# A change to a kernel

A Trainium2 kernel in raw Bass. Each change is traced through the code before it is run; then its result is given, and at the end why.

## The inputs

The reference program's inputs, by name, type and shape:

~~~text
x: float32 [4, 512, 128]
ctx_1024: float32 [4, 77, 128]
itok_BxS_0_1023: int32 [4, 512]
itok_BxS2_0_2047: int32 [4, 77]
mask_Bx1xSxS2_if1: int32 [4, 1, 512, 77]
L0_xattn_W_out: float32 [128, 128]
L0_xattn_b_out: float32 [128]
L0_ffn_W1: float32 [8, 128, 512]
L0_ffn_b1: float32 [8, 512]
L0_ffn_W2: float32 [8, 512, 128]
L0_ffn_b2: float32 [8, 128]
L0_ffn_Wr: float32 [128, 8]
L0_ffn_br: float32 [8]
L1_xattn_W_q: float32 [128, 128]
L1_xattn_b_q: float32 [128]
L1_xattn_W_k: float32 [128, 128]
L1_xattn_b_k: float32 [128]
L1_xattn_W_v: float32 [128, 128]
L1_xattn_b_v: float32 [128]
L1_ffn_router_w: float32 [128, 8]
L1_ffn_router_b: float32 [8]
L1_ffn_sw1: float32 [128, 256]
L1_ffn_sb1: float32 [256]
L1_ffn_sw2: float32 [256, 128]
L1_ffn_sb2: float32 [128]
L1_ffn_rw1: float32 [8, 128, 256]
L1_ffn_rb1: float32 [8, 256]
L1_ffn_rw2: float32 [8, 256, 128]
L1_ffn_rb2: float32 [8, 128]
L2_xattn_q1_w: float32 [128, 128]
L2_xattn_q2_w: float32 [128, 128]
L2_xattn_kv1_w: float32 [256, 128]
L2_xattn_kv2_w: float32 [256, 128]
L2_xattn_proj_w: float32 [128, 128]
L2_xattn_proj_b: float32 [128]
L2_xattn_norm_w: float32 [128]
L2_xattn_lambda_1: float32 [1, 16, 1, 1]
L2_xattn_lambda_2: float32 [1, 16, 1, 1]
L2_ffn_Wg: float32 [128, 8]
L2_ffn_bg: float32 [8]
L2_ffn_W1: float32 [8, 128, 512]
L2_ffn_b1: float32 [8, 512]
L2_ffn_W2: float32 [8, 512, 128]
L2_ffn_b2: float32 [8, 128]
L3_xattn_Wqkv: float32 [384, 128]
L3_xattn_Wout: float32 [128, 128]
L3_xattn_b_out: float32 [128]
L3_xattn_Wgate: float32 [128, 128]
L3_xattn_b_gate: float32 [128]
L3_xattn_gamma: float32 [128]
L3_xattn_beta: float32 [128]
L3_ffn_rms_weight: float32 [128]
L3_ffn_gate_w: float32 [8, 128]
L3_ffn_w1: float32 [8, 448, 128]
L3_ffn_w2: float32 [8, 128, 448]
L3_ffn_w3: float32 [8, 448, 128]
~~~

## The kernel

This version passes the check below. Parts that the changes do not touch are left out, as marked.

~~~python
from contextlib import ExitStack
import numpy as np
import concourse.bass as bass
from concourse import mybir
F32 = mybir.dt.float32
F32R = mybir.dt.float32r
I32 = mybir.dt.int32
ALU = mybir.AluOpType
ACT = mybir.ActivationFunctionType
AX = mybir.AxisListType
P = 128
B, S, K, D = 4, 512, 77, 128
NT = B * S // P
TG = S // P
NG = NT // TG
H, HD = 16, D // 16
RG, HR = 4, 4
E = 8
# ... lines 19 to 28 left out
VW = HD + 1
NHM = 3 * (NBLK - 1) + BLOCKS[-1][1]
VB = 12
# ... lines 32 to 57 left out
def build(nc, x_in, par_in, mask_in, w_in, out):
    ctx = ExitStack()
    def sb(name, shape, dt=F32):
        return ctx.enter_context(nc.sbuf_tensor(name, shape, dt))
# ... lines 62 to 69 left out
    def plain_sem(name):
        return ctx.enter_context(nc.semaphore(name))
    roles = {}
    class Signal:
        def __init__(self, role, total):
            sm, base = roles.get(role) or (ctx.enter_context(nc.semaphore(role)), 0)
            self.sem, self.base, self.total = sm, base, total
            roles[role] = (sm, base + total)
        def at(self, n):
            return self.base + n
    def sem(name, total=1):
        return Signal(name, total)
    with ctx:
        X = sb("X", [P, NT, D])
        xn = sb("xn", [P, NT, D])
        x_low = under("x_low", [NT * P])[0]
        xnT = sb("xnT", [P, NT * P])
        x_up = under("x_up", [NT * P])[0]
        qa = sb("qa", [P, NT * P])
        qb = sb("qb", [P, NT * P])
# ... lines 90 to 109 left out
        rstd = sb("rstd", [P, NT])
        vare = sb("vare", [P, NT])
        mhalf = sb("mhalf", [P, NT])
# ... lines 113 to 130 left out
        PS = ctx.enter_context(nc.psum_tensor("PS", [P, 8, 512], F32))
        def pc(name, rows=P):
            at, n = COLUMN[name]
            return par[0:rows, at:at + n]
        ident = pc("ident")
# ... lines 136 to 142 left out
        v_step = plain_sem("vector_step")
# ... lines 144 to 198 left out
        def kv_stage(tag):
# ... lines 200 to 254 left out
                                     bias=pc("L3x_beta")).then_inc(kv_read.sem, 1)
# ... lines 256 to 275 left out
            def vector_keys(v, st):
                for i, w in enumerate(keysW):
                    n = first_k + i
                    src = PS[:, bank(n), 0:B * K]
# ... lines 280 to 292 left out
            def vector_values(v, st):
# ... lines 294 to 302 left out
                for b in range(B):
                    src = (pc("ctx", K) if tag == "L0x" else PS[0:K, bank(n_v), :])[:, b * D:b * D + D]
# ... lines 305 to 308 left out
            def vector_blocks(v, st, which):
                for i in which:
# ... lines 311 to 314 left out
                    if i == 0:
                        nc.vector.tensor_tensor(vfull[:, :, 0:3 * VW].rearrange("p b (n w) -> p b n w", w=VW),
                                                by_block[:, :, 0:3, :], ms[:, :, 0:3, :].to_broadcast([P, B, 3, VW]),
                                                ALU.mult).then_inc(v_step, st.one())
                        v.wait_ge(v_step, st.n)
                    dst = vblk[:, :, VB * i * VW:(VB * i + width) * VW].rearrange("p b (n w) -> p b n w", w=VW)
                    nc.vector.tensor_tensor(dst, by_block[:, :, 0:width, :], ms.to_broadcast([P, B, width, VW]), ALU.mult)\
# ... lines 322 to 326 left out
            if tag == "L3x":
# ... lines 328 to 338 left out
                vector_values(v, st)
                vector_blocks(v, st, (0, 1, 2))
            keys_ready = {"L0x": (kv_read, 1), "L1x": (kv_read, 1), "L2x": (kv_read, 2)}.get(tag)
# ... lines 342 to 348 stand in the diff
            xn_ready = sem("xn", NT)
            xT_psum = sem("xT_psum", NG)
# ... lines 351 to 357 stand in the diff
                            x_ready(v, t)
                            src = X[:, t, :]
                        else:
                            src = xn[:, t, :]
                        if level and second == "rms":
                            nc.vector.scalar_tensor_tensor(fin[:, t % 4, :], src, 1.0, src, ALU.mult, ALU.mult,
                                                                 accum_out=mv[:, t, 1:2]).then_inc(v_step, st.one())
                        else:
                            nc.vector.bn_stats(stats[:, t, :], src).then_inc(v_step, st.one())
                    v.wait_ge(v_step, st.n)
                    if level and second == "rms":
                        nc.vector.tensor_scalar(vare[:, TG * g:TG * g + TG], mv[:, TG * g:TG * g + TG, 1], 1.0 / D,
                                                RMS_EPS, ALU.mult, ALU.add).then_inc(var_ready.sem, 1)
                        return
                    for t in range(TG * g, TG * g + TG):
                        nc.vector.bn_aggr(mv[:, t, :], stats[:, t, :]).then_inc(v_step, st.one())
                    v.wait_ge(v_step, st.n)
# ... lines 375 to 381 stand in the diff
                        if level and second == "rms":
                            ins = nc.vector.tensor_scalar(dst, src, rstd[:, t:t + 1], None, ALU.mult)
                        else:
                            ins = nc.vector.tensor_scalar(dst, src, mv[:, t, 0:1], rstd[:, t:t + 1],
                                                          ALU.subtract, ALU.mult)
                        if level == levels - 1:
# ... lines 388 to 417 stand in the diff
                    route(pe, NG - 1)
            def scalar(a, st):
                for g in range(NG):
# ... lines 421 to 432 stand in the diff
            q_psum = sem("q_psum", n * NG)
            q_used = sem("q_rotated" if tag == "L3x" else "q_copied", n * NG)
            q_ready = sem("q_ready", NG if tag == "L3x" else 0)
            def tensor(pe):
                for g in range(NG):
                    pe.wait_ge(xT_ready.sem, xT_ready.at(g + 1))
                    for s in range(n):
# ... lines 440 to 446 stand in the diff
                    for i in range(n * NG):
                        g, s = i // n, i % n
# ... lines 449 to 470 stand in the diff
            q = [xnT] if tag == "L0x" else [qa, qb]
            scale = {"L0x": float(D) ** -0.5, "L2x": float(HD) ** -0.5, "L3x": 1.0}[tag]
            spread = pc("headsc" if tag == "L3x" else "heads")
            kb_ready = sem("kb_ready", sets * B)
            scores_ready = sem("scores", units)
            scores_used = sem("scores_used", units)
            to_shift = sem("to_shift", 0 if sets == 2 else units)
            shifted = sem("shifted_2" if sets == 2 else "shifted", units)
            exp_ready = sem("exp", units)
            pT_psum = sem("pT_psum", 3 * units)
            pT_ready = sem("pT", 3 * units)
            o_psum = sem("o_psum", units)
            o_used = sem("o_used", units)
# ... lines 484 to 487 left out
            x_done = sem("x_done", NT)
            if tag == "L3x":
# ... lines 490 to 493 left out
            if tag == "L2x":
                ss_ready = sem("square_sum", NT)
                rms_ready = sem("rms", NT)
# ... lines 497 to 503 left out
            def tensor(pe):
                def scores(u):
                    t, s = tile_of(u), u % sets
                    b = t // TG
                    pe.wait_ge(q_ready.sem, q_ready.at(q_per * (b + 1)))
                    pe.wait_ge(kb_ready.sem, kb_ready.at(sets * b + s + 1))
                    if u:
                        pe.wait_ge(scores_used.sem, scores_used.at(u))
                    for r in range(RG):
                        last = nc.tensor.matmul(PS[:, r, 0:HR * K], q[s][:, t * P:t * P + P],
                                                kb[:, s, b % 2, HR * r:HR * r + HR, :], start=True, stop=True)
                    last.then_inc(scores_ready.sem, 1)
                def transposes(u):
                    pe.wait_ge(exp_ready.sem, exp_ready.at(u + 1))
                    for i, blocks in enumerate(groups):
                        n = 3 * u + i
                        if n >= 2:
                            pe.wait_ge(pT_ready.sem, pT_ready.at(n - 1))
                        for j in blocks:
                            w = BLOCKS[j][2]
                            last = nc.tensor.transpose(PS[0:w, 4 + n % 2, (j % 4) * P:(j % 4) * P + P],
                                                       exps_of(u)[:, j * P:j * P + w], ident)
                        last.then_inc(pT_psum.sem, 1)
                def weighted(u):
# ... lines 528 to 530 left out
                    for j, (h0, nh, w) in enumerate(BLOCKS):
# ... lines 532 to 536 left out
                        else:
                            last = nc.tensor.matmul(PS[:, 6, h0 * VW:(h0 + nh) * VW], pT,
                                                    vblk[0:w, b, 3 * j * VW:(3 * j + nh) * VW],
                                                    start=False, stop=j == NBLK - 1)
                    last.then_inc(o_psum.sem, 1)
                def out_transpose(t):
                    pe.wait_ge(o_ready.sem, o_ready.at(t + 1))
                    if t:
                        free = g_in if tag == "L3x" else x_done
                        pe.wait_ge(free.sem, free.at(t))
                    nc.tensor.transpose(PS[:, 7, 0:P], (oc2 if tag == "L2x" else oc)[:, t % 2, :], ident)\
                        .then_inc(oT_psum.sem, 1)
                def out_project(t):
                    pe.wait_ge(oT_ready.sem, oT_ready.at(t + 1))
                    last = nc.tensor.matmul(PS[:, 7, P:2 * P], ocT[:, t % 2, :], pc(f"{tag}_wo"), start=True, stop=True)
                    if tag == "L3x":
                        last = nc.tensor.matmul(PS[:, 7, 2 * P:3 * P], pc("L3x_wo"), ocT[:, t % 2, :],
                                                start=True, stop=True)
                    last.then_inc(y_psum.sem, 1)
                def gate(t):
                    pe.wait_ge(aT_ready.sem, aT_ready.at(t + 1))
                    nc.tensor.matmul(PS[:, 7, 3 * P:4 * P], attT[:, t % 2, :], pc("L3x_wg"), start=True, stop=True)\
                        .then_inc(g_psum.sem, 1)
                read, n_read = kv["all_read"]
                pe.wait_ge(read.sem, read.at(n_read))
# ... lines 562 to 573 stand in the diff
                    if u < units:
                        weighted(u)
                    if done is not None and tag == "L3x":
                        gate(done)
            def vector(v, st):
                def maxima(u):
# ... lines 580 to 582 left out
                    dst = score[:, u % 3, :, :]
                    dst4 = dst.rearrange("p (r h) k -> p r h k", r=RG)
# ... lines 585 to 593 left out
                    else:
                        other, op = pc("tbias")[:, (t % TG) * K:(t % TG) * K + K], ALU.add
# ... lines 596 to 598 left out
                    nc.vector.tensor_reduce(m, dst, AX.X, ALU.max).then_inc(to_shift.sem, 1)
                def normalise(u):
# ... lines 601 to 606 left out
                    if tag == "L2x" and s:
                        nc.vector.tensor_tensor(r, r, lam[:, :], ALU.mult).then_inc(v_step, st.one())
# ... lines 609 to 611 left out
                    if tag != "L2x":
                        nc.vector.tensor_tensor(heads, o[:, :, 0:HD], rb, ALU.mult).then_inc(o_used.sem, 1)
# ... lines 614 to 619 left out
                    second = fin[:, 0, :].rearrange("p (h d) -> p h d", h=H)
# ... lines 621 to 638 left out
                def finish(t):
                    v.wait_ge(y_psum.sem, y_psum.at(t + 1))
                    y, att, xt = PS[:, 7, P:2 * P], fin[:, 2, :], X[:, t, :]
                    nc.vector.tensor_tensor(att, y, pc(f"{tag}_bo"), ALU.add).then_inc(v_step, st.one())
                    if tag != "L3x":
                        v.wait_ge(v_step, st.n)
                        nc.vector.tensor_tensor(xt, xt, att, ALU.add).then_inc(x_done.sem, 1)
# ... lines 646 to 649 left out
                    nc.vector.tensor_tensor(gdiff[:, t % 2, :], att, xn[:, t, :], ALU.subtract).then_inc(v_step, st.one())
                    nc.vector.tensor_tensor(xt, xt, xn[:, t, :], ALU.add).then_inc(v_step, st.one())
# ... lines 652 to 655 left out
                def gate_out(t):
# ... lines 657 to 662 left out
                    nc.vector.tensor_tensor(d, d, g, ALU.mult).then_inc(v_step, st.one())
                    v.wait_ge(v_step, st.n)
                    nc.vector.tensor_tensor(X[:, t, :], X[:, t, :], d, ALU.add).then_inc(x_done.sem, 1)
                if tag == "L2x":
                    nc.vector.tensor_tensor(lam[:, :], pc("L2x_lam1"), pc("L2x_lam2"), ALU.subtract).then_inc(v_step, st.one())
# ... lines 668 to 672 left out
                for u in range(units + sets + (tag == "L3x")):
                    done = after_unit(u) if u < units + sets else None
                    if tag == "L3x" and u >= 2:
                        gate_in(u - 2)
                    if done is not None:
                        if tag == "L2x":
                            root_mean_square(done)
                        evacuate_oT(done)
                    if u + 2 < units:
                        maxima(u + 2)
                    if tag == "L3x" and u >= 2:
                        gate_out(u - 2)
                    if done is not None:
# ... lines 686 to 691 stand in the diff
                    a.wait_ge(ready.sem, ready.at(u + 1))
                    nc.scalar.activation(score[:, u % 3, :, :], score[:, u % 3, :, :], ACT.Exp, scale=scale)\
                        .then_inc(exp_ready.sem, 1)
                exps(0)
                for u in range(units + sets + (tag == "L3x")):
                    if tag == "L3x" and u >= 2:
                        t = u - 2
                        a.wait_ge(g_in.sem, g_in.at(t + 1))
                        nc.scalar.activation(gin[:, t % 2, :], gin[:, t % 2, :], ACT.Exp, scale=-1.0).then_inc(g_exp.sem, 1)
                    if u < units:
                        for i, blocks in enumerate(groups):
# ... lines 703 to 707 left out
                            nc.scalar.activation(hT[:, u % 2, i, 0:full], PS[:, 4 + n % 2, 0:full], ACT.Copy)\
                                .then_inc(*((pT_ready.sem, 1) if full == width else (a_step, st.one())))
                            if full < width:
                                rows = BLOCKS[-1][2]
                                nc.scalar.activation(hT[0:rows, u % 2, i, full:width], PS[0:rows, 4 + n % 2, full:width],
                                                     ACT.Copy).then_inc(pT_ready.sem, 1)
                    if u + 1 < units:
                        exps(u + 1)
            def pool(p, st):
                def spread_keys(b):
                    for s in range(sets):
                        if b >= 2:
                            p.wait_ge(scores_ready.sem, scores_ready.at(sets * TG * (b - 1)))
                        keysT = kv["keysT"][s][:, b * K:b * K + K].unsqueeze(1).to_broadcast([P, H, K])
                        nc.gpsimd.tensor_tensor(kb[:, s, b % 2, :, :], keysT, spread.unsqueeze(2).to_broadcast([P, H, K]),
                                                ALU.mult).then_inc(kb_ready.sem, 1)
                def shift(u):
                    p.wait_ge(to_shift.sem, to_shift.at(u + 1))
                    nc.gpsimd.tensor_tensor(score[:, u % 3, :, :], score[:, u % 3, :, :],
                                            mx[:, u % 3, :].unsqueeze(2).to_broadcast([P, H, K]), ALU.subtract)\
                        .then_inc(shifted.sem, 1)
                keys, n_keys = kv["kT_ready"]
                p.wait_ge(keys.sem, keys.at(n_keys))
                spread_keys(0)
                for t in range(NT):
                    if t % TG == 0 and t // TG + 1 < B:
                        if sets == 2 or t > 0:
                            spread_keys(t // TG + 1)
                    if sets == 1:
# ... lines 737 to 742 stand in the diff
                                                RMS_EPS, ALU.mult, ALU.add).then_inc(p_step, st.one())
# ... lines 744 to 751 stand in the diff
            pT_psum = sem("pT_psum", B)
            pT_ready = sem("pT", B)
            o_psum = sem("o_psum", B)
            x_done = sem("x_done", NT)
            def tensor(pe):
                def scores(b):
                    pe.wait_ge(q_ready.sem, q_ready.at(b + 1))
                    if b >= 2:
                        pe.wait_ge(shifted.sem, shifted.at(b - 1))
                    for j in range(TG):
                        t = TG * b + j
                        last = nc.tensor.matmul(PS[:, b % 2, j * K:j * K + K], qa[:, t * P:t * P + P],
                                                k1T[:, b * K:b * K + K], start=True, stop=True)
                    last.then_inc(scores_ready.sem, 1)
                read, n_read = kv["all_read"]
                pe.wait_ge(read.sem, read.at(n_read))
                scores(0)
                for b in range(B):
# ... lines 770 to 772 left out
                    for j in range(TG):
                        last = nc.tensor.transpose(PS[0:K, 2 + b % 2, j * P:j * P + P], score[:, b % 2, j, :], ident)
                    last.then_inc(pT_psum.sem, 1)
                    pe.wait_ge(pT_ready.sem, pT_ready.at(b + 1))
                    if b >= 2:
                        pe.wait_ge(x_done.sem, x_done.at(TG * (b - 1)))
                    for j in range(TG):
                        last = nc.tensor.matmul(PS[:, 4 + b % 2, j * P:j * P + P], hT[0:K, b % 2, 0, j * P:j * P + P],
                                                v1[:, b, :], start=True, stop=True)
                    last.then_inc(o_psum.sem, 1)
            def vector(v, st):
                def shift(b):
                    v.wait_ge(scores_ready.sem, scores_ready.at(b + 1))
                    ps = PS[:, b % 2, 0:TG * K].rearrange("p (j k) -> p j k", j=TG)
                    m = mx[:, b % 2, 0:TG]
                    nc.vector.tensor_reduce(m, ps, AX.X, ALU.max).then_inc(v_step, st.one())
                    v.wait_ge(v_step, st.n)
                    nc.vector.tensor_tensor(score[:, b % 2, 0:TG, :], ps, m.unsqueeze(2).to_broadcast([P, TG, K]),
                                            ALU.subtract).then_inc(shifted.sem, 1)
                shift(0)
                for b in range(B):
                    if b + 1 < B:
                        shift(b + 1)
                    v.wait_ge(exp_ready.sem, exp_ready.at(b + 1))
                    r = rec[:, b % 2, 0:TG]
                    nc.vector.tensor_reduce(r, score[:, b % 2, 0:TG, :], AX.X, ALU.add).then_inc(v_step, st.one())
                    v.wait_ge(v_step, st.n)
                    nc.vector.reciprocal(r, r).then_inc(v_step, st.one())
                    v.wait_ge(v_step, st.n)
                    v.wait_ge(o_psum.sem, o_psum.at(b + 1))
                    for j in range(TG):
# ... lines 804 to 809 stand in the diff
                    nc.scalar.activation(score[:, b % 2, 0:TG, :], score[:, b % 2, 0:TG, :], ACT.Exp,
                                         scale=float(D) ** -0.5).then_inc(exp_ready.sem, 1)
                exps(0)
                for b in range(B):
                    a.wait_ge(pT_psum.sem, pT_psum.at(b + 1))
# ... lines 815 to 821 stand in the diff
            e_out = sem("route_exp", 1)
            w_ready = sem("w", 1)
            wT_psum = sem("wT_psum", 0 if tag == "L3f" else NG)
# ... lines 825 to 831 left out
            def tensor(pe, g):
                pe.wait_ge(xT_ready.sem, xT_ready.at(g + 1))
                for t in range(TG * g, TG * g + TG):
                    last = nc.tensor.matmul(PS[:, 6, t * E:t * E + E], xnT[:, t * P:t * P + P], pc(f"{tag}_wr"),
                                            start=True, stop=True)
                    if t % TG == TG - 1:
                        last.then_inc(logits_psum.sem, 1)
            def tensor_counts(pe):
                if tag == "L2f":
                    pe.wait_ge(oh_ready.sem, oh_ready.at(2))
                    for i in range(2):
                        oh = rt[:, 4 + i, :, :]
                        nc.tensor.matmul(PS[:, 7, i * P:i * P + P], pc("before"), oh, start=True, stop=True)
                        last = nc.tensor.matmul(PS[:, 7, (2 + i) * P:(3 + i) * P], pc("ones"), oh, start=True, stop=True)
                    last.then_inc(count_psum.sem, 1)
            def tensor_b2(pe):
# ... lines 848 to 850 left out
                for g in range(NG):
                    if g >= 2:
                        pe.wait_ge(wT_ready.sem, wT_ready.at(g - 1))
                    for j in range(TG):
                        last = nc.tensor.transpose(PS[0:n_e, 6 + g % 2, j * P:j * P + P], wts[:, TG * g + j, 0:n_e], ident)
                    last.then_inc(wT_psum.sem, 1)
                for g in range(NG):
# ... lines 858 to 860 left out
                    for j in range(TG):
                        t = TG * g + j
                        last = nc.tensor.matmul(PS[:, 6 + g % 2, j * P:j * P + P], qb[0:n_e, t * P:t * P + P],
# ... lines 864 to 875 left out
            def vector(v, st, middle):
# ... lines 877 to 879 left out
                lg, pr, eq, key, oh1, oh2, rest, w = (rt[:, i, :, :] for i in range(8))
# ... lines 881 to 921 left out
                else:
# ... lines 923 to 952 left out
                    if tag == "L2f":
                        v.wait_ge(count_psum.sem, count_psum.at(1))
                        before = PS[:, 7, 0:2 * P].rearrange("p (t e) -> p t e", e=E)
# ... lines 956 to 967 left out
                        nc.vector.tensor_tensor(work, pos, before, ALU.add).then_inc(v_step, st.one())
                        v.wait_ge(v_step, st.n)
                        oh12 = rt[:, 4:6, :, :].rearrange("p a t e -> p (a t) e")
                        nc.vector.tensor_tensor(pos, work, oh12, ALU.mult).then_inc(v_step, st.one())
# ... lines 972 to 977 left out
                        nc.vector.tensor_tensor(work, oh12, both.unsqueeze(2).to_broadcast([P, 2 * NT, E]), ALU.mult).then_inc(v_step, st.one())
# ... lines 979 to 984 left out
                    if tag == "L1f":
                        nc.vector.memset(wts[:, :, E:E + 1], 1.0).then_inc(v_step, st.one())
                        nc.vector.tensor_tensor(wv, pr, eq, ALU.mult).then_inc(w_ready.sem, 1)
                    else:
                        nc.vector.tensor_tensor(w, pr, eq, ALU.mult).then_inc(v_step, st.one())
                        v.wait_ge(v_step, st.n)
                        nc.vector.tensor_tensor(wv, w, over_e(g12), ALU.mult).then_inc(w_ready.sem, 1)
            def vector_first(v):
                for g in range(NG):
                    xs = X[:, TG * g:TG * g + TG, :]
                    if tag == "L3f":
                        other = xn[:, TG * g:TG * g + TG, :]
                    else:
                        v.wait_ge(b2_psum.sem, b2_psum.at(g + 1))
                        other = PS[:, 6 + g % 2, :].rearrange("p (t d) -> p t d", d=D)
                    nc.vector.tensor_tensor(xs, xs, other, ALU.add).then_inc(x_first.sem, 1)
# ... lines 1001 to 1007 stand in the diff
                if f:
                    f(*args)
            upper_ready, logits_read, x_first = nm["upper_ready"], ro["logits"], ro["x_first"]
# ... lines 1011 to 1013 left out
            steps = n_e * NG
            h_psum = sem("h_psum", steps * chunks)
            h_ready = sem("h_gated" if gated else "h", steps * chunks)
            x_split = sem("x_lower", NG)
            w_split = sem("w_halves", n_e)
            upper, halves = split_space(tag)
            y_psum = sem("y_psum", steps)
            y_used = sem("y_used", TG * steps)
            if gated:
                s_ready = sem("silu", steps * chunks)
            def tensor(pe):
                def hidden(n):
# ... lines 1026 to 1030 left out
                    cols = slice(g * 512, g * 512 + 512)
                    banks = 2 if gated else 4
                    for k in range(chunks):
# ... lines 1034 to 1036 left out
                        for m in range(2 if gated else 1):
                            w_up, w_low = (halves[:, e % 2, m, u, k * rows:(k + 1) * rows] for u in range(2))
                            dst = PS[0:rows, 2 * m + i % banks, :]
                            nc.tensor.matmul(dst, w_up, upper[:, cols], start=True, stop=False)
                            nc.tensor.matmul(dst, w_up, x_low[:, cols], start=False, stop=False)
                            last = nc.tensor.matmul(dst, w_low, upper[:, cols], start=False, stop=True)
                        last.then_inc(h_psum.sem, 1)
                def output(n):
# ... lines 1045 to 1050 left out
                    for j in range(TG):
                        for k in range(chunks):
                            last = nc.tensor.matmul(PS[:, 4 + n % 2, j * P:j * P + P],
                                                    hT[0:rows, n % 2, k, j * P:j * P + P], w2[0:rows, e, k, :],
                                                    start=k == 0, stop=k == chunks - 1)
                    last.then_inc(y_psum.sem, 1)
                nm["tensor"](pe, ro["tensor"])
                hidden(0)
                ro["tensor_counts"](pe)
                for n in range(steps):
                    if n + 1 < steps:
                        hidden(n + 1)
                    output(n)
# ... lines 1064 to 1069 stand in the diff
            def scalar(a, st):
                ro["scalar"](a, st)
                for i in range(steps * chunks):
                    n, k = i // chunks, i % chunks
                    if n == 3 and k == 0:
                        ro["scalar_b2"](a, st)
# ... lines 1076 to 1082 left out
                    else:
# ... lines 1084 to 1086 left out
                        nc.scalar.activation(hT[:, n % 2, k, :], PS[:, i % 4, :], c["act"],
                                             bias=pc(f"{tag}_b1")[:, col:col + 1]).then_inc(h_ready.sem, 1)
            def vector(v, st):
                def gate(n):
                    for k in range(chunks):
                        i = n * chunks + k
                        v.wait_ge(s_ready.sem, s_ready.at(i + 1))
                        if k == 0 and n >= 2:
                            v.wait_ge(y_psum.sem, y_psum.at(n - 1))
                        nc.vector.tensor_tensor(hT[0:rows, n % 2, k, :], gact[0:rows, i % 2, :], PS[0:rows, 2 + i % 2, :],
                                                ALU.mult).then_inc(h_ready.sem, 1)
                ro["vector"](v, st, lambda: gate(0) if gated else None)
                v.wait_ge(ro["w_ready"].sem, ro["w_ready"].at(1))
                for n in range(steps):
                    e, g = n // NG, n % NG
                    if n == 2:
                        v.wait_ge(y_used.sem, y_used.at(2 * TG))
                        if not gated:
                            ro["vector_first"](v)
                        v.wait_ge(x_first.sem, x_first.at(NG))
                    if gated and n + 1 < steps:
                        gate(n + 1)
                    v.wait_ge(y_psum.sem, y_psum.at(n + 1))
                    for j in range(TG):
                        t = TG * g + j
                        if n >= NG:
                            v.wait_ge(y_used.sem, y_used.at(TG * (n - NG) + j + 1))
                        nc.vector.scalar_tensor_tensor(X[:, t, :], PS[:, 4 + n % 2, j * P:j * P + P],
# ... lines 1115 to 1120 stand in the diff
                    p.wait_ge(h_psum.sem, h_psum.at(chunks * NG * (e - 1)))
                ws = [w1, w3] if gated else [w1]
                for m, w in enumerate(ws):
                    nc.gpsimd.tensor_copy(halves[:, e % 2, m, 0, :], w[:, e, :]).then_inc(p_step, st.one())
                p.wait_ge(p_step, st.n)
                for m, w in enumerate(ws):
                    ins = nc.gpsimd.tensor_tensor(halves[:, e % 2, m, 1, :], w[:, e, :],
                                                  halves[:, e % 2, m, 0, :].bitcast(F32), ALU.subtract)
                    ins.then_inc(*((w_split.sem, 1) if w is ws[-1] else (p_step, st.one())))
# ... lines 1130 to 1132 left out
            def pool(p, st):
                for g in range(NG):
                    p.wait_ge(upper_ready.sem, upper_ready.at(g + 1))
                    p.wait_ge(logits_read.sem, logits_read.at(g + 1))
                    cols = slice(g * 512, g * 512 + 512)
                    nc.gpsimd.tensor_tensor(x_low[:, cols], xnT[:, cols], upper[:, cols].bitcast(F32), ALU.subtract)\
                        .then_inc(x_split.sem, 1)
                for e in range(1, n_e):
                    split_weights(p, st, e)
                    if e == 3 and kv and kv["pool"]:
                        kv["pool"](p, st)
            return dict(tensor=tensor, vector=vector, scalar=scalar, pool=pool, pool_early=pool_early, x_done=y_used, base=TG * NG * (n_e - 1))
        stages = []
        def constants_vector(v, st):
# ... lines 1147 to 1149 left out
            nc.vector.memset(mhalf[:, :], -0.5).then_inc(v_step, st.one())
# ... lines 1151 to 1153 left out
            m = qb[:, 0:NT * K].bitcast(I32).rearrange("p (t k) -> p t k", t=NT)
            nc.vector.tensor_scalar(bound[:, :, :], m, 0, 3.0e38, ALU.not_equal, ALU.mult).then_inc(v_step, st.one())
# ... lines 1156 to 1160 left out
        stages.append(dict(vector=constants_vector, pool=constants_pool))
# ... lines 1162 to 1166 left out
        stages.append(dict(tensor=tensor_start))
        def after(sm, base=0):
# ... lines 1169 to 1171 left out
        def add(st):
            stages.append({k: st.get(k) for k in ("tensor", "vector", "scalar", "pool")})
            return st
        x_ready = loaded
# ... lines 1176 to 1201 stand in the diff
            x_ready = after(ff["x_done"], ff["base"])
        final = sem("x_final", NT)
        block = ctx.enter_context(nc.Block())
        @block.sync
        def _(sp):
            sync_program(sp, final, x_dones)
# ... lines 1208 to 1213 left out
        def _(v):
# ... lines 1215 to 1218 left out
            for t in range(NT):
                x_ready(v, t)
                v.sem_inc(final.sem, 1)
# ... lines 1222 to 1234 left out
def bilinear(n_in, n_out):
    scale = n_out / n_in
    inv = 1.0 / scale
    kernel_scale = max(inv, 1.0)
    at = (np.arange(n_out, dtype=np.float64) + 0.5) * inv - 0.5
# ... lines 1240 to 1245 left out
def tables():
    pos = np.arange(128, dtype=np.float64)
    dist = np.abs(pos[None, :] - pos[:, None])
    bias = np.exp(-dist * 0.1) - dist * 0.05
# ... lines 1250 to 1255 left out
    cos = np.cos(ang)[:, d % half].T
    sin = np.sin(ang)[:, d % half].T * np.where(d < half, -1.0, 1.0)[:, None]
# ... lines 1258 to 1261 left out
    before = np.arange(P)[:, None] < np.arange(P)[None, :]
    return dict(ident=np.eye(P), heads=heads, headsc=heads * float(HD) ** -0.5, hmask=hmask, wrap=wrap, before=before, ones=np.ones((P, P)), cos=cos, sin=sin, tbias=tb,
                iota=np.tile(np.arange(E), (P, 1)))
# ... lines 1265 to 1286 left out
        L1x_bq=col(a["L1_xattn_b_q"]), L1x_bk=col(a["L1_xattn_b_k"]), L1x_bv=row(a["L1_xattn_b_v"]),
# ... lines 1288 to 1295 left out
        L3x_gamma=col(a["L3_xattn_gamma"]), L3x_beta=col(a["L3_xattn_beta"]),
        L3f_rms=col(a["L3_ffn_rms_weight"]), L3f_wr=a["L3_ffn_gate_w"].T,
    )
    pack = np.zeros((P, NPAR), np.float32)
    for name, (at, n) in COLUMN.items():
# ... lines 1301 to 1320 left out
    for f, ws in w.items():
# ... lines 1322 to 1331 left out
~~~

## The check

Each version is built for the chip and then run in the instruction-level simulator with its race detector on. The run must end, and the outputs must be finite and agree with the reference within bounds. A version can fail by a data race, a semaphore race, a deadlock, NaN or inf, wrong values, a read of memory that it has not written, or a refusal by the build. The simulator fills memory that was never written with NaN and refuses most reads of bytes that still belong to an earlier tile.

## Change 1, to the kernel above

~~~diff
--- before.py
+++ after.py
@@ -342,7 +342,7 @@
             return dict(parts=parts, pool=pool_ctx if tag == "L3x" else None, tensor_start=tensor_start,
                         vector_start=vector_start, keysT=keysT, kT_ready=keys_ready or (kT_ready, 1),
                         all_read=(kv_read, total))
-        def norm_stage(tag, x_ready, second=None, post=None):
+        def norm_stage(tag, x_ready, second=None, post=None, before=None):
             levels = 2 if second else 1
             var_ready = sem("var", levels * NG)
             rstd_ready = sem("rstd", levels * NG)
@@ -351,7 +351,12 @@
             xT_ready = sem("xT", NG)
             upper = split_space(tag)[0] if tag in FFNS else None
             upper_ready = sem("x_upper", NG) if tag in FFNS else None
-            def vector(v, st):
+            order = [(level, g) for level in range(levels) for g in range(NG)]
+            if before == "ffn":
+                order.sort(key=lambda level_g: level_g[1])
+            bank = 6 if before == "ffn" else 0 if tag == "L1f" else 4
+            taken = {None: 0, "attention": NG - 1, "ffn": NG}[before]
+            def vector_functions(v, st):
                 def statistics(level, g):
                     for t in range(TG * g, TG * g + TG):
                         if level == 0:
@@ -375,7 +380,7 @@
                     nc.vector.tensor_scalar(vare[:, TG * g:TG * g + TG], mv[:, TG * g:TG * g + TG, 1], LN_EPS, None,
                                             ALU.add).then_inc(var_ready.sem, 1)
                 def apply(level, g):
-                    v.wait_ge(rstd_ready.sem, rstd_ready.at(NG * level + g + 1))
+                    v.wait_ge(rstd_ready.sem, rstd_ready.at(order.index((level, g)) + 1))
                     for t in range(TG * g, TG * g + TG):
                         src = X[:, t, :] if level == 0 else xn[:, t, :]
                         dst = xn[:, t, :] if level == 0 else qa[:, t * D:t * D + D]
@@ -388,30 +393,51 @@
                             ins.then_inc(xn_ready.sem, 1)
                         else:
                             ins.then_inc(v_step, st.one())
+                return statistics, apply
+            def vector_tile(v, st, t):
+                statistics, apply = vector_functions(v, st)
+                if t % TG == TG - 1 and t < NT - 1:
+                    statistics(0, t // TG)
+                if t % TG == 0 and t:
+                    apply(0, t // TG - 1)
+            def vector_group(v, st, g):
+                statistics, apply = vector_functions(v, st)
                 for level in range(levels):
                     if level:
                         v.wait_ge(v_step, st.n)
-                    for g in range(NG + 1):
+                    statistics(level, g)
+                    apply(level, g)
+            def vector(v, st):
+                statistics, apply = vector_functions(v, st)
+                for level in range(levels if taken < NG else 0):
+                    first = 0 if level else taken
+                    if level:
+                        v.wait_ge(v_step, st.n)
+                    for g in range(first, NG + 1):
                         if g < NG:
                             statistics(level, g)
-                        if g:
+                        if g > first:
                             apply(level, g - 1)
+            def pool_group(p, level, g):
+                c = slice(TG * g, TG * g + TG)
+                p.wait_ge(var_ready.sem, var_ready.at(order.index((level, g)) + 1))
+                nc.gpsimd.tensor_tensor(rstd[:, c], vare[:, c], mhalf[:, c], ALU.pow).then_inc(rstd_ready.sem, 1)
             def pool(p, st):
-                for n in range(levels * NG):
-                    c = slice(TG * (n % NG), TG * (n % NG) + TG)
-                    p.wait_ge(var_ready.sem, var_ready.at(n + 1))
-                    nc.gpsimd.tensor_tensor(rstd[:, c], vare[:, c], mhalf[:, c], ALU.pow).then_inc(rstd_ready.sem, 1)
+                for level, g in order[taken if before == "attention" else 0:]:
+                    pool_group(p, level, g)
+            def transpose_group(pe, g):
+                pe.wait_ge(xn_ready.sem, xn_ready.at(TG * (g + 1)))
+                if g >= 2:
+                    read = upper_ready or xT_ready
+                    pe.wait_ge(read.sem, read.at(g - 1))
+                for j in range(TG):
+                    t = TG * g + j
+                    src = xn[:, t, :] if levels == 1 else qa[:, t * D:t * D + D]
+                    last = nc.tensor.transpose(PS[:, bank + g % 2, j * P:j * P + P], src, ident)
+                last.then_inc(xT_psum.sem, 1)
             def tensor(pe, route=None):
-                for g in range(NG):
-                    pe.wait_ge(xn_ready.sem, xn_ready.at(TG * (g + 1)))
-                    if g >= 2:
-                        read = upper_ready or xT_ready
-                        pe.wait_ge(read.sem, read.at(g - 1))
-                    for j in range(TG):
-                        t = TG * g + j
-                        src = xn[:, t, :] if levels == 1 else qa[:, t * D:t * D + D]
-                        last = nc.tensor.transpose(PS[:, 4 + g % 2, j * P:j * P + P], src, ident)
-                    last.then_inc(xT_psum.sem, 1)
+                for g in range(NG - 1 if before == "ffn" else 0, NG):
+                    transpose_group(pe, g)
                     if route and g:
                         route(pe, g - 1)
                 if route:
@@ -421,12 +447,14 @@
                     a.wait_ge(xT_psum.sem, xT_psum.at(g + 1))
                     cols = slice(g * 512, g * 512 + 512)
                     scale, bias = post or (1.0, 0.0)
-                    nc.scalar.activation(xnT[:, cols], PS[:, 4 + g % 2, :], ACT.Identity, scale=scale,
+                    nc.scalar.activation(xnT[:, cols], PS[:, bank + g % 2, :], ACT.Identity, scale=scale,
                                          bias=bias).then_inc(xT_ready.sem, 1)
                     if upper is not None:
-                        nc.scalar.activation(upper[:, cols], PS[:, 4 + g % 2, :], ACT.Identity,
+                        nc.scalar.activation(upper[:, cols], PS[:, bank + g % 2, :], ACT.Identity,
                                              scale=scale, bias=bias).then_inc(upper_ready.sem, 1)
-            return dict(vector=vector, pool=pool, tensor=tensor, scalar=scalar, ready=xT_ready, upper_ready=upper_ready)
+            return dict(vector=vector, pool=pool, tensor=tensor, scalar=scalar, ready=xT_ready, upper_ready=upper_ready,
+                        vector_tile=vector_tile, vector_group=vector_group, pool_group=pool_group,
+                        transpose_group=transpose_group)
         def proj_stage(tag, xT_ready):
             ws = {"L1x": ["L1x_wq"], "L2x": ["L2x_q1", "L2x_q2"], "L3x": ["L3x_q", "L3x_qr"]}[tag]
             n = len(ws)
@@ -440,7 +468,7 @@
                         i = n * g + s
                         if i >= 2:
                             pe.wait_ge(q_used.sem, q_used.at(i - 1))
-                        nc.tensor.matmul(PS[:, 6 + i % 2, :], pc(ws[s]), xnT[:, g * 512:g * 512 + 512],
+                        nc.tensor.matmul(PS[:, 4 + i % 2, :], pc(ws[s]), xnT[:, g * 512:g * 512 + 512],
                                          start=True, stop=True).then_inc(q_psum.sem, 1)
             if tag != "L3x":
                 def scalar(a, st):
@@ -449,22 +477,22 @@
                         a.wait_ge(q_psum.sem, q_psum.at(i + 1))
                         dst = (qa, qb)[s][:, g * 512:g * 512 + 512]
                         if tag == "L1x":
-                            ins = nc.scalar.activation(dst, PS[:, 6 + i % 2, :], ACT.Identity, bias=pc("L1x_bq"))
+                            ins = nc.scalar.activation(dst, PS[:, 4 + i % 2, :], ACT.Identity, bias=pc("L1x_bq"))
                         else:
-                            ins = nc.scalar.activation(dst, PS[:, 6 + i % 2, :], ACT.Copy)
+                            ins = nc.scalar.activation(dst, PS[:, 4 + i % 2, :], ACT.Copy)
                         ins.then_inc(q_used.sem, 1)
                 return dict(tensor=tensor, scalar=scalar, ready=q_used, per=n, used=q_used, projections=n)
             def vector(v, st):
                 for g in range(NG):
                     c = slice(g * 512, g * 512 + 512)
                     v.wait_ge(q_psum.sem, q_psum.at(2 * g + 1))
-                    nc.vector.tensor_tensor(qa[:, c], PS[:, 6, :], pc("cos"), ALU.mult).then_inc(q_used.sem, 1)
+                    nc.vector.tensor_tensor(qa[:, c], PS[:, 4, :], pc("cos"), ALU.mult).then_inc(q_used.sem, 1)
                     v.wait_ge(q_psum.sem, q_psum.at(2 * g + 2))
-                    nc.vector.tensor_tensor(qb[:, c], PS[:, 7, :], pc("sin"), ALU.mult).then_inc(q_used.sem, 1)
+                    nc.vector.tensor_tensor(qb[:, c], PS[:, 5, :], pc("sin"), ALU.mult).then_inc(q_used.sem, 1)
                     v.wait_ge(q_used.sem, q_used.at(2 * g + 2))
                     nc.vector.tensor_tensor(qa[:, c], qa[:, c], qb[:, c], ALU.add).then_inc(q_ready.sem, 1)
             return dict(tensor=tensor, vector=vector, ready=q_ready, per=1, used=q_used, projections=n)
-        def attention_stage(tag, q_ready, q_per, kv):
+        def attention_stage(tag, q_ready, q_per, kv, after_nm):
             kb = kb_of[tag]
             sets = 2 if tag == "L2x" else 1
             units = NT * sets
@@ -562,12 +590,14 @@
                 scores(0)
                 scores(1)
                 for u in range(units + sets):
+                    if u == 0:
+                        transposes(0)
                     if u + 2 < units:
                         scores(u + 2)
                     done = after_unit(u)
                     if done is not None:
                         out_transpose(done)
-                    if u < units:
+                    if 0 < u < units:
                         transposes(u)
                     if done is not None:
                         out_project(done)
@@ -686,6 +716,9 @@
                         finish(done)
                     if u < units:
                         normalise(u)
+                    final = u - 2 if tag == "L3x" and u >= 2 else done if tag != "L3x" else None
+                    if final is not None:
+                        after_nm["vector_tile"](v, st, final)
             def scalar(a, st):
                 def exps(u):
                     ready = scores_used if sets == 2 else shifted
@@ -737,6 +770,9 @@
                         shift(t)
                         if t == 0:
                             spread_keys(1)
+                    g, left = divmod(t - (7 if tag == "L3x" else 6), TG)
+                    if sets == 1 and left == 0 and 0 <= g < NG - 1:
+                        after_nm["pool_group"](p, 0, g)
                     if tag == "L2x":
                         p.wait_ge(ss_ready.sem, ss_ready.at(t + 1))
                         nc.gpsimd.tensor_scalar(oss[:, t % 2:t % 2 + 1], oss[:, t % 2:t % 2 + 1], 1.0 / D,
@@ -744,8 +780,10 @@
                         p.wait_ge(p_step, st.n)
                         nc.gpsimd.tensor_tensor(osr[:, t % 2:t % 2 + 1], oss[:, t % 2:t % 2 + 1], mhalf[:, 0:1],
                                                 ALU.pow).then_inc(rms_ready.sem, 1)
+                        if t % TG == TG - 1 and t < NT - 1:
+                            after_nm["pool_group"](p, 0, t // TG)
             return dict(tensor=tensor, vector=vector, scalar=scalar, pool=pool, x_done=x_done)
-        def single_stage(tag, q_ready, kv):
+        def single_stage(tag, q_ready, kv, after_nm):
             scores_ready = sem("scores", B)
             shifted = sem("shifted", B)
             exp_ready = sem("exp", B)
@@ -804,6 +842,7 @@
                         t = TG * b + j
                         nc.vector.scalar_tensor_tensor(X[:, t, :], PS[:, 4 + b % 2, j * P:j * P + P], r[:, j:j + 1],
                                                        X[:, t, :], ALU.mult, ALU.add).then_inc(x_done.sem, 1)
+                        after_nm["vector_tile"](v, st, t)
             def scalar(a, st):
                 def exps(b):
                     a.wait_ge(shifted.sem, shifted.at(b + 1))
@@ -815,7 +854,10 @@
                     nc.scalar.activation(hT[0:K, b % 2, 0, :], PS[0:K, 2 + b % 2, :], ACT.Copy).then_inc(pT_ready.sem, 1)
                     if b + 1 < B:
                         exps(b + 1)
-            return dict(tensor=tensor, vector=vector, scalar=scalar, x_done=x_done)
+            def pool(p, st):
+                for g in range(NG - 1):
+                    after_nm["pool_group"](p, 0, g)
+            return dict(tensor=tensor, vector=vector, scalar=scalar, pool=pool, x_done=x_done)
         def route_stage(tag, xT_ready):
             logits_psum = sem("logits", NG)
             e_in = sem("route_in", 1)
@@ -1001,7 +1043,7 @@
             return dict(tensor=tensor, tensor_counts=tensor_counts, tensor_b2=tensor_b2, vector=vector,
                         vector_first=vector_first, scalar=scalar, scalar_b2=scalar_b2, w_ready=w_ready, x_first=x_first,
                         logits=logits_psum)
-        def ffn_stage(tag, nm, ro, kv=None):
+        def ffn_stage(tag, nm, ro, kv=None, after_nm=None):
             kv_parts = kv["parts"] if kv else {}
             def kv_part(engine, step, *args):
                 f = kv_parts.get(engine, {}).get(step)
@@ -1064,6 +1106,8 @@
                     if n == 1:
                         ro["tensor_b2"](pe)
                     kv_part("tensor", n, pe)
+                    if after_nm and n - (steps - NG) >= 1:
+                        after_nm["transpose_group"](pe, n - (steps - NG) - 1)
                 if tag in w_done:
                     pe.wait_ge(y_used.sem, y_used.at(TG * steps))
                     pe.sem_inc(w_done[tag], 1)
@@ -1115,6 +1159,8 @@
                                                        wts[:, t, e:e + 1], X[:, t, :], ALU.mult, ALU.add)\
                             .then_inc(y_used.sem, 1)
                     kv_part("vector", n, v, st)
+                    if after_nm and n >= steps - NG:
+                        after_nm["vector_group"](v, st, g)
             def split_weights(p, st, e):
                 p.wait_ge(w_loaded[tag][w_third(tag, e)], 48 if gated else 32)
                 if e >= 2:
@@ -1176,26 +1222,29 @@
         x_dones = []
         for layer in range(4):
             tag = f"L{layer}x"
+            next_norm = {}
             if layer == 0:
                 kv = kv_stage(tag)
                 nm = add(norm_stage(tag, x_ready))
                 add(dict(tensor=kv["tensor_start"], vector=kv["vector_start"]))
-                at = add(attention_stage(tag, nm["ready"], 1, kv))
+                at = add(attention_stage(tag, nm["ready"], 1, kv, next_norm))
             else:
-                nm = add(norm_stage(tag, x_ready, "ln" if layer == 3 else None,
-                                    (pc("L3x_gamma"), pc("L3x_beta")) if layer == 3 else None))
+                nm = norm_stage(tag, x_ready, "ln" if layer == 3 else None,
+                                (pc("L3x_gamma"), pc("L3x_beta")) if layer == 3 else None, before="ffn")
+                norm_after_ffn.update(nm)
+                add(nm)
                 pj = add(proj_stage(tag, nm["ready"]))
-                at = add(single_stage(tag, pj["ready"], kv) if layer == 1 else
-                         attention_stage(tag, pj["ready"], pj["per"], kv))
+                at = add(single_stage(tag, pj["ready"], kv, next_norm) if layer == 1 else
+                         attention_stage(tag, pj["ready"], pj["per"], kv, next_norm))
             x_dones.append(at["x_done"])
             x_ready = after(at["x_done"])
             tag = f"L{layer}f"
-            if layer == 3:
-                nm = norm_stage(tag, x_ready, "rms", (pc("L3f_rms"), 0.0))
-            else:
-                nm = norm_stage(tag, x_ready)
+            nm = norm_stage(tag, x_ready, "rms" if layer == 3 else None,
+                            (pc("L3f_rms"), 0.0) if layer == 3 else None, before="attention")
+            next_norm.update(nm)
             kv = kv_stage(f"L{layer + 1}x") if layer < 3 else None
-            ff = ffn_stage(tag, nm, route_stage(tag, nm["ready"]), kv)
+            norm_after_ffn = {} if layer < 3 else None
+            ff = ffn_stage(tag, nm, route_stage(tag, nm["ready"]), kv, norm_after_ffn)
             add(dict(pool=ff["pool_early"]))
             add({k: nm[k] for k in ("vector", "scalar", "pool")})
             add(ff)
~~~

### Trace

1. The hunks in order.
 - `norm_stage` gains `before`, `order`, `bank` and `taken`. `vector` splits into `vector_functions`, `vector_tile` and `vector_group`.
 - `apply` indexes `rstd_ready` by `order`.
 - `pool_group` and `transpose_group` are cut out of their loops. Transposes use banks 6/7, 0/1 or 4/5.
 - The norm scalar reads `bank + g % 2`.
 - `proj_stage` moves from banks 6/7 to 4/5.
 - Attention on PE runs `transposes(0)` before `scores(2)`. Its vector calls `vector_tile`, its pool `pool_group`; `single_stage` does likewise and gains a pool program.
 - `ffn_stage` calls `transpose_group` and `vector_group` in its last NG steps.
 - The driver links these through `next_norm` and `norm_after_ffn`.

2. Is each group done exactly once? NT=16, TG=4, NG=4.
 - `before="attention"`: `vector_tile` gives statistics at t=3, 7, 11 (t=15 is shut out by `t < NT - 1`) and apply at t=4, 8, 12. The norm vector starts at `taken`=3: statistics(0,3), then apply(0,3). Level 1 starts at 0 with all four groups.
 - Pool does groups 0 to 2 in attention, then `order[3:]`, which for L3f is (0,3),(1,0)...(1,3). `order.index` matches this sequence.
 - `before="ffn"`: `vector_group` runs at n=steps-4..steps-1 with g=0..3, and the norm vector loops zero times. PE transposes groups 0, 1, 2 at n-(steps-4)=1, 2, 3, and the norm tensor does group 3. For L3x `order` is (0,0),(1,0),(0,1)..., the order in which `vector_group` increments `var`. The counts agree.

3. Are the dictionaries filled before use? `next_norm.update(nm)` and `norm_after_ffn.update(nm)` run while stages are collected. The bodies, `if after_nm` among them, run when the engine programs are emitted. Layer 3 passes None. Every key used is in the returned dict.

4. Can the shared roles mix counts? `var` and `xn` are incremented only by vector, `rstd` only by pool, `xT_psum` by PE and `xT` by scalar. Bases follow creation order L0x, L0f, L1x..., and each engine increments in that order, since one norm is finished before the next begins. No other incrementer is printed.

5. Does pool's new wait stall attention? For one set, `divmod(t - 6, 4)` hits t=6, 10, 14. At t=6, after `shift(6)`, pool waits for var 1.
 - Vector at u=4 runs `maxima(6)`, then `finish(3)`, `normalise(4)`, `vector_tile(3)`. None needs `shift(7)`.
 - At u=5, `apply(0,0)` waits for rstd 1, and pool already holds what it needs.
 - L3x is one later: tile 3 is final at u=5, where `maxima(7)` was issued, and pool waits at t=7. The last is t=15, with tile 11 at u=13 and `maxima(15)`.
 - L2x: pool waits after t=3's rms. Scores then in flight are tiles 4 to 5, whose keys came from `spread_keys(1)` at t=0. `spread_keys(2)` is needed only from tile 8.
 `after_unit` is left out; its range fits done = u-1 for one set. No cycle appears.

6. Does moving `transposes(0)` ahead of `scores(2)` deadlock? It waits for exp 1, which needs maxima(0), exps(0) and, for one set, shift(0). The third group (n=2) waits for pT 1, a scalar copy in its u=0 trip, before `exps(1)`. None depends on scores(2). Vector's `maxima(2)` merely comes later.

7. Can the ffn loop deadlock? At n=steps-3 PE issues hidden(steps-2) and output(steps-3), then `transpose_group(0)` waits for xn 4.
 - Vector at step steps-4 needs output(steps-4) and, if gated, hidden(steps-3); both are earlier on PE.
 - Pool's norm program follows its ffn program, whose last waits are on earlier `h_psum`.
 - At n=steps-1, `transpose_group(2)` waits for xT 1. Scalar reaches it after its last ffn activation, whose hidden(steps-1) was issued at n=steps-2. This closes.

8. Read-after-write inside the new pieces. `statistics` waits through `x_ready` (y_used or x_done), on `v_step` before `bn_aggr` and again before `vare`. `apply` waits for rstd. `vector_group` waits on `v_step` before level 1 reads `xn`. Pool overwrites `rstd` for level 1 only after var from a vector instruction following the level 0 reads. The Trainium skill says a DVE drain does not make a same-engine read-after-write safe; each such pair here has a wait.

9. `xn` is now written during attention. Its PE transposes precede the attention matmuls, and `y_psum` (in `single_stage`, `o_psum`) orders vector after them. For L3x, `finish(t)` reads `xn[:, t, :]`; apply of group t//4-1 touches only tiles already finished on the same engine.

10. `qa` in L2f: `vector_group` level 1 writes `qa` cols g at step steps-4+g. `under("x_up")` just before `qa` suggests that `upper` may share these bytes; `under` and `split_space` are left out. If so, the last reader of cols g is hidden(steps-4+g), earlier on PE than the output whose `y_psum` vector awaited, and hidden(n+1) reads the next columns. Likewise scalar's early `xnT` write at group g follows `xT_psum`, after the last read of a possible `x_low` there. Where `halves` lies is not printed.

11. PSUM banks, guarded by bank as the Trainium skill asks.
 - L1f transposes use 0/1: PE has by then passed exp-fed transposes of b=3, so vector's `shift` reads of both banks are over. Bank 4/5 o reads may still run, and the change to 0 avoids them.
 - L0f, L2f, L3f use 4/5: the last `weighted` needs the scalar copies of pT (its waits, lines 528-536, are left out).
 - Logits in bank 6 may start earlier than before. PE has passed `out_project(15)`, which depends through `o_ready` on the normalise that read bank 6.
 - Projection in 4/5: ffn y there was read before xn 16, for which `transpose_group(3)` waited on PE first. Attention's `transposes(0)` follow the projection reads through exp 1.
 - Transposes in 6/7 in the ffn: b2 was read at n=2, counts earlier. Group 2 waits for xT 1 and group 3 for xT 2. The kv parts' banks and steps are left out; vector's kv reads at earlier steps precede xn on its queue.

12. ffn y: output(1) of L1f writes bank 5, last read by single b=3. `nm["tensor"]` ended with a wait for xn 16, after all x_done. Closed.

13. Operands: pool's pow on SBUF, PE transposes into PSUM and scalar reads are the old instructions at other banks, and there is no new allocation.

14. Nothing printed fails. The riskiest new access is the ffn-time transpose into banks 6/7 and the `qa`/`xn` writes beside the last expert; `pe.wait_ge(xn_ready.sem, xn_ready.at(TG * (g + 1)))` with vector's `y_psum` wait closes the visible part. The remaining risk is a race with unseen aliases or kv banks. The forecast is a pass.

Verdict before the run: it passes the check (chance of passing: 74 in 100).

### Result

The version failed with a data race.

~~~text
PsumBankConflict: PSUM bank conflict (core 0): PE WRITE(PS) and the earlier Activation READ(PS) both use PSUM bank 1, partitions 0-31, and nothing orders them: the earlier instruction is Activation instruction #249 and engine PE is only synchronized with Activation instructions through #248.
Prior Instruction I-11826 : ACT Activation out=[dt.float32r@x_up0_set+1536:[[2048, 128], [1, 512]]] in=[dt.float32@PS_set+512:[[4096, 128], [1, 512]], 0, 1, 0] func=ActivationFunctionType.Identity  update:S[x_upper]++1
Current Instruction I-2109 :  PE Matmult out=[dt.float32@PS_set+512:[[4096, 128], [1, 512]]] in=[dt.float32r@x_up0_set:[[2048, 128], [1, 512]], dt.float32r@w_halves0_set+128:[[2048, 128], [1, 128]]] start_tensor_calc=True stop_tensor_calc=False tile_size=(128, 128) tile_position=(0, 0) 
~~~

## Trying a fix

The earlier access is the Activation read of bank 1 that writes `x_up0_set+1536`, which is group 3 of the norm's `upper`, with `x_upper` as its increment. The PE write reads `w_halves0_set+128` and columns 0 of `x_up0_set`: k=1 of `hidden(0)`, whose ungated destination is bank `i % 4` = 1. The new `bank = ... 0 if tag == "L1f" else 4` put group 3 in bank 0 + 3 % 2 = 1. The last `route` waits only for `xT` of group 3, instruction #248; the `upper` activation is the next one, #249. Step 11 looked at earlier users of banks 0/1, not at this later one. PE needs the fourth `x_upper` before `hidden(0)`. Keeping the banks preserves early transposes beside the bank 4/5 reads. With banks 4/5, `output` follows scalar's later activations, so those norms were covered.

~~~diff
--- before.py
+++ after.py
@@ -1098,4 +1098,5 @@
                     last.then_inc(y_psum.sem, 1)
                 nm["tensor"](pe, ro["tensor"])
+                pe.wait_ge(upper_ready.sem, upper_ready.at(NG))
                 hidden(0)
                 ro["tensor_counts"](pe)
~~~

The wait covers both scalar reads of every group, so `hidden(0)` may write banks 0 and 1. Scalar needs only transposes that PE has already issued, so no cycle arises. The next `x_upper` increments follow later PE work, so the count cannot mix. The main risk is a second conflict further on: kv reads at left-out banks beside the early transposes into 6/7, or an unseen alias in L2f or L3x. A pass is more likely than not. Chance of passing: 77 in 100.

The patched version passed the check.

The run confirms that the `x_upper` wait cures the race; the patched version was not run on a chip. The wait stands in every `ffn_stage`, though only L1f's norm uses banks 0 and 1, so the other stages give up any overlap of `hidden(0)` with the last `upper` copy. A wait limited to L1f is another choice. Even there, only the writes from k=1 on need it: k=0 writes bank 0, whose last norm reads come before #248, which `route` waits for. "`output` follows scalar's later activations" guesses at `output`'s waits, which are left out.

## Why change 1 failed

The deciding rule is in the message and in the Trainium skill's PSUM page: two engines must not access one bank and quadrant at once. Before the change, the transposes used banks 4 and 5 while `hidden` used 0 to 3, so no `hidden` write could meet a norm read.

On a chip, an overlap raises `PSUM_COLLISION` and corrupts reads, and an early write could replace data not yet copied. Whether the timing overlaps is not run.

The trace in hindsight. Step 11 went wrong by omission. It says of L1f that "vector's `shift` reads of both banks are over" and that "the change to 0 avoids them". Both statements hold ("them" are the o reads of banks 4 and 5), but it never lists who writes banks 0 and 1 next. The code's own `read = upper_ready or xT_ready` shows that the second copy is the one that frees a bank.

Step 12 did look forward, but only at ffn output in bank 5. Its wording that `nm["tensor"]` "ended with a wait for xn 16" is false: that wait stands in the last `transpose_group`, and `route` with its `xT_ready` wait comes after.

Step 14's "Nothing printed fails" falls with step 11, and so does its claim that the remaining risk lay in "unseen aliases or kv banks". Both accesses and `route`'s wait are printed. The waits inside `hidden` are left out, so the print gave a conflict to flag, and the message settled that nothing ordered it.

To carry over. When a change moves a PSUM result to other banks, list the next user of those banks on another engine, reader or writer, as well as the previous one. If an engine reads a bank twice, check that the next user's wait covers the last read.
